# A change to a kernel

A Trainium2 kernel in raw Bass. Each change is traced through the code before it is run; then its result is given, and at the end why.

## The inputs

From the reference program:

~~~python
kernel_name = 'mk_macaron_d1_jaxref_r4_9a4957'
~~~

The reference program's inputs, by name, type and shape:

~~~text
L0_attn_x: float32 [4, 1024, 256]
L0_attn_ln_w: float32 [256]
L0_attn_ln_b: float32 [256]
L0_attn_W_in: float32 [256, 1120]
L0_attn_conv_w: float32 [4, 1, 544]
L0_attn_conv_b: float32 [544]
L0_attn_A_log: float32 [64]
L0_attn_Dp: float32 [64]
L0_attn_dt_bias: float32 [64]
L0_attn_rms_w: float32 [512]
L0_attn_W_out: float32 [512, 256]
L0_ffn_router_w: float32 [8, 256]
L0_ffn_w1: float32 [8, 256, 512]
L0_ffn_w2: float32 [8, 512, 256]
~~~

## The kernel

This version passes the check below. Parts that the changes do not touch are left out, as marked.

~~~python
import math
from contextlib import ExitStack
import concourse.bass as bass
from concourse import mybir
F32, F16 = mybir.dt.float32, mybir.dt.float16
U32, I32 = mybir.dt.uint32, mybir.dt.int32
ALU = mybir.AluOpType
ACT = mybir.ActivationFunctionType
AX = mybir.AxisListType
ds = bass.ds
P = 128
B, T, D = 4, 1024, 256
E, HID = 8, 512
QT = P // B
NT = B * T // P
KD, KH = D // P, HID // P
CAP = B * T + P
NS = 2 * NT + E
WSCALE = 64.0
EPS = 1e-5
DI, DS_, DC, NH = 512, 16, 4, 64
HP = DI // NH
NB = DI // P
C_ID, C_INC, C_GT, C_BLK, C_HALF, C_QM, C_BM, C_IOTA, C_ECAP, C_TRI, C_TAB = range(11)
STAGE = 2
ARENA = 8 * 1024
CLAMP = -110.0
DOWN = 2.0 ** -20
A_LOG_MAX = 88.0
C_W = [P, P, P, B * DS_, P, QT, B, E, E, 1, NS]
C_OFF = [sum(C_W[:i]) for i in range(len(C_W) + 1)]
V_LNW, V_LNB, V_CW, V_CB, V_RMS, V_DTB, V_DP, V_AL = range(8)
V_W = [KD, KD, (NB + 1) * DC, NB + 1, NB, NH, NH, NH]
V_OFF = [sum(V_W[:i]) for i in range(len(V_W) + 1)]
RUN = dict.fromkeys(("var", "rstd", "count_ps", "pad", "table", "slots"), 1)
# ... lines 36 to 40 left out
TABLE_STEPS = 43
class Chain:
    def __init__(self, eng, sem, per_tile, before=0):
        self.eng, self.sem, self.per, self.before = eng, sem, per_tile, before
    def at(self, tile):
        self.base, self.n = tile * self.per + self.before * self.per, 0
    def link(self, ins):
        self.n += 1
        ins.then_inc(self.sem, 1)
        self.eng.wait_ge(self.sem, self.base + self.n)
    def done(self):
        assert self.n == self.per, (self.n, self.per)
def build(nc, a, out):
    with ExitStack() as ctx:
        def sb(name, shape, dt=F32):
            return ctx.enter_context(nc.sbuf_tensor(name, shape, dt))
        def sem(name):
            return ctx.enter_context(nc.semaphore(name))
        banks = [ctx.enter_context(nc.psum_tensor(f"bank{i}", [P, 512], F32)) for i in range(8)]
        X = sb("X", [P, NT * D])
# ... lines 61 to 65 left out
        def const(i, n=None):
            return cst[:, C_OFF[i]:C_OFF[i] + (n or C_W[i])]
# ... lines 68 to 73 left out
        disp = nc.dram_tensor("disp", (E * CAP, 2 * D), F16, kind="Internal").ap()
        yrows = nc.dram_tensor("yrows", (NS * P, D), F32, kind="Internal").ap()
        arena = sb("arena", [P, ARENA])
        used = [0]
        def carve(cols, dt=F32, rows=P):
            n = cols * (1 if dt != F16 else 0) or cols // 2
            at, used[0] = used[0], used[0] + n
            assert used[0] <= ARENA, used[0]
            v = arena[0:rows, at:at + n]
            return v if dt == F32 else v.bitcast(dt)
# ... lines 84 to 133 left out
        R = [carve(NH * QT) for p in range(2)]
# ... lines 135 to 139 left out
        wo = sb("wo", [P, NB * D])
# ... lines 141 to 145 left out
        U = [sb(f"U{p}", [P, (NB + 1) * B * (QT + DC - 1)]) for p in range(2)]
        cv = sb("cv", [P, (NB + 1) * P])
        th = sb("th", [P, (NB + 1) * P])
# ... lines 149 to 163 left out
        y1 = sb("y1", [P, DI])
        y2 = sb("y2", [P, DI])
        tz = sb("tz", [P, DI])
        gz = [sb(f"gz{p}", [P, DI]) for p in range(2)]
        G = sb("G", [P, DI])
        GT = carve(DI)
# ... lines 170 to 172 left out
        mss = sb("mss", [P, 3])
        s = {}
        def S(name):
            if name not in s:
                s[name] = sem(name)
            return s[name]
        def hold(eng, name):
            eng.sem_inc(S(f"held_{name}"), 1)
        def Xk(k):
            return X[:, ds(k * D, D)] if not isinstance(k, int) else X[:, k * D:(k + 1) * D]
        def row(t, k, n):
            return t[:, ds(k * n, n)]
        xv = a["x"].rearrange("b (k t) d -> k b t d", t=QT)
        ov = out.rearrange("b (k t) d -> k b t d", t=QT)
        NCHUNK = E * KD * HID // 2048
# ... lines 188 to 205 left out
        def split_weights(dve, act):
            n = 0
            for w in (w1, w2):
                for c in range(NCHUNK):
                    hi, lo = (w[h][:, c * 2048:(c + 1) * 2048] for h in "hl")
                    if act:
                        act.wait_ge(S(f"stage_in{n % 2}"), 32 * (n // 2 + 1))
                        act.activation(hi, stage[n % 2][:, :], ACT.Copy, scale=WSCALE).then_inc(S("high_done"), 1)
                    else:
                        dve.wait_ge(S("high_done"), n + 1)
# ... lines 216 to 231 left out
        def pool_rstd(pool, r):
            if r == 0:
                pool.memset(mhalf[:, :], -0.5).then_inc(S("mhalf_set"), 1)
                pool.memset(zrow[:, :], 0.0).then_inc(S("zrow_set"), 1)
            pool.wait_ge(S("mhalf_set"), 1)
            pool.wait_ge(S("var"), 1 + r * RUN["var"])
            pool.tensor_tensor(rstd[:, :], var[:, :], mhalf[:, :], ALU.pow).then_inc(S("rstd"), 1)
# ... lines 239 to 322 left out
        def route_act(act, r):
            if r == 0:
                act.sem_inc(S("drow_free"), 2)
            with act.Fori(0, NT // 2) as i:
                for p in range(2):
                    k = i * 2 + p
                    act.wait_ge(S("xh"), k + 1 + r * RUN["xh"])
                    act.wait_ge(S("drow_free"), k + 1 + r * RUN["drow_free"])
                    act.activation(drow[p][:, 0:D], xh[p][:, :], ACT.Copy).then_inc(S("hi"), 1)
                    act.wait_ge(S("xt_ps"), k + 1 + r * RUN["xt_ps"])
                    act.activation(xT[p][:, :], banks[p][:, 0:D], ACT.Copy).then_inc(S("xt"), 1)
                    act.wait_ge(S("lo"), k + 1 + r * RUN["lo"])
                    act.wait_ge(S("hi"), k + 1 + r * RUN["hi"])
# ... lines 336 to 382 left out
        def experts_sync(sp, r):
            sp.wait_ge(S("padded"), 16 * E + r * RUN["padded"])
            sp.wait_ge(S("table"), 1 + r * RUN["table"])
            if r == 0:
                sp.sem_inc(S("xin_free"), 2)
            with sp.Fori(0, NS // 2) as i:
                for p in range(2):
                    t = i * 2 + p
                    at = sp.value_load(tabi[0:1, ds(t + NS, 1)], min_val=0, max_val=E * CAP - P)
                    sp.wait_ge(S("xin_free"), t + 1 + r * RUN["xin_free"])
                    sp.dma_start(xin[p][:, :], disp[ds(at, P), :]).then_inc(S(f"xin_{p}"), 16)
        def experts_store(pool, r):
            with pool.Fori(0, NS // 2) as i:
                for p in range(2):
                    t = i * 2 + p
                    pool.wait_ge(S("ysb"), t + 1 + r * RUN["ysb"])
                    pool.dma_start(yrows[ds(t * P, P), :], ysb[p][:, :]).then_inc(S(f"yst_{p}"), 16)
        def experts_pe(pe, r):
            pe.wait_ge(S("table"), 1 + r * RUN["table"])
            def turn(i, p, t):
                pe.wait_ge(S(f"xin_{p}"), i * 16 + 16 + r * RUN["xin"])
                pe.wait_ge(S("xth_free"), t + 1 + r * RUN["xth_free"])
                for c in range(4):
                    m = pe.transpose(banks[p].bitcast(F16)[:, c * P:(c + 1) * P], xin[p][:, c * P:(c + 1) * P], ident16)
                m.then_inc(S("turned"), 1)
            def up(p, t):
                e = pe.value_load(tabi[0:1, ds(t, 1)], min_val=0, max_val=E - 1)
                pe.wait_ge(S("xth"), t + 1 + r * RUN["xth"])
                pe.wait_ge(S("h_free"), t + 1 + r * RUN["h_free"])
                for m in range(KH):
                    o = banks[2 + p][:, m * P:(m + 1) * P]
                    for c in range(KD):
                        hi, lo = xTh[p][:, c * P:(c + 1) * P], xTh[p][:, (KD + c) * P:(KD + c + 1) * P]
                        for n, (w, x) in enumerate((("h", hi), ("h", lo), ("l", hi))):
                            mm = pe.matmul(o, w1[w][:, ds(e * (KD * HID) + (c * HID + m * P), P)], x,
                                           start=c == 0 and n == 0, stop=c == KD - 1 and n == 2)
                mm.then_inc(S("up"), 1)
            def down(p, t):
                e = pe.value_load(tabi[0:1, ds(t, 1)], min_val=0, max_val=E - 1)
                pe.wait_ge(S("hl"), t + 1 + r * RUN["hl"])
                pe.wait_ge(S("y_free"), t + 1 + r * RUN["y_free"])
                o = banks[4 + p][:, 0:D]
                for c in range(KH):
                    hi, lo = hh[p][:, c * P:(c + 1) * P], hl[p][:, c * P:(c + 1) * P]
                    for n, (x, w) in enumerate(((hi, "h"), (hi, "l"), (lo, "h"))):
                        mm = pe.matmul(o, x, w2[w][:, ds(e * (KH * D) + c * D, D)],
                                       start=c == 0 and n == 0, stop=c == KH - 1 and n == 2)
                mm.then_inc(S("down"), 1)
# ... lines 431 to 445 left out
        def experts_act(act, r):
            def relu(p, t):
                act.wait_ge(S("up"), t + 1 + r * RUN["up"])
                act.wait_ge(S("hl_free"), t + 1 + r * RUN["hl_free"])
                act.activation(hr[p][:, :], banks[2 + p][:, :], ACT.Relu, scale=1.0 / WSCALE).then_inc(S("hr"), 1)
                act.wait_ge(S("hr"), t + 1 + r * RUN["hr"])
                act.sem_inc(S("h_free"), 1)
                act.wait_ge(S("hh_free"), t + 1 + r * RUN["hh_free"])
                act.activation(hh[p][:, :], hr[p][:, :], ACT.Square).then_inc(S("hh"), 1)
            def yout(p, t, i):
                act.wait_ge(S("down"), t + 1 + r * RUN["down"])
                act.sem_inc(S("hh_free"), 1)
                if not isinstance(i, int) or i:
                    act.wait_ge(S(f"yst_{p}"), i * 16 + r * RUN["yst"])
                act.activation(ysb[p][:, :], banks[4 + p][:, 0:D], ACT.Copy).then_inc(S("ysb"), 1)
                act.wait_ge(S("ysb"), t + 1 + r * RUN["ysb"])
                act.sem_inc(S("y_free"), 1)
# ... lines 463 to 466 left out
            def pair(i):
                relu(1, i * 2 + 1)
                yout(0, i * 2, i)
                relu(0, i * 2 + 2)
                yout(1, i * 2 + 1, i)
# ... lines 472 to 479 left out
            def take(p, t):
                dve.wait_ge(S("turned"), t + 1 + r * RUN["turned"])
                dve.sem_inc(S("xin_free"), 1)
                dve.tensor_copy(xTh[p][:, :], banks[p].bitcast(F16)[:, 0:4 * P]).then_inc(S("xth"), 1)
            def low(p, t):
                dve.wait_ge(S("hr"), t + 1 + r * RUN["hr"])
                dve.sem_inc(S("xth_free"), 1)
                dve.tensor_tensor(hq[p][:, :], hr[p][:, :], hr[p][:, :], ALU.mult).then_inc(S("hq"), 1)
                dve.wait_ge(S("hq"), t + 1 + r * RUN["hq"])
                dve.wait_ge(S("hh"), t + 1 + r * RUN["hh"])
                dve.tensor_tensor(hl[p][:, :], hq[p][:, :], hh[p][:, :], ALU.subtract).then_inc(S("hl"), 1)
                dve.wait_ge(S("hl"), t + 1 + r * RUN["hl"])
                dve.sem_inc(S("hl_free"), 1)
# ... lines 493 to 517 left out
        def combine_dve(dve, r):
            with dve.Fori(0, NT // 2) as i:
                for p in range(2):
                    k = i * 2 + p
                    dve.wait_ge(S(f"yg_{p}"), i * 32 + 32 + r * RUN["yg"])
                    for j in range(2):
                        dve.scalar_tensor_tensor(out=Xk(k), in0=yg[p][j][:, :], scalar=wts[:, ds(k * 2 + j, 1)],
                                                 in1=Xk(k), op0=ALU.mult, op1=ALU.add).then_inc(S("xnew"), 1)
                        dve.wait_ge(S("xnew"), k * 2 + (j + 1) + r * RUN["xnew"])
                    dve.sem_inc(S("yg_free"), 1)
        def vc(i, j=0, n=None):
            return vec[:, V_OFF[i] + j:V_OFF[i] + j + (n or V_W[i])]
        def heads(ap, n):
            return ap.unsqueeze(2).to_broadcast([ap.shape[0], NH, n])
        def by_head(ap):
            return ap.rearrange("p (h e) -> p h e", h=NH)
        def taps(p, lo, n):
            return U[p][:, :].rearrange("p (j b t) -> p j b t", b=B, t=QT + DC - 1)[:, :, :, lo:lo + n]
        def mamba_load(sp):
            for t, name in ((wz, "wz"), (wx, "wx"), (wbc, "wbc"), (wdt, "wdt"), (wo, "wo")):
                sp.dma_start(t[:, :].rearrange("p (c n) -> p c n", n=a[name].shape[1]),
                             a[name].rearrange("(c p) n -> p c n", p=P)).then_inc(S("m_in"), 16)
            sp.dma_start(vec[:, :], a["vectors"]).then_inc(S("m_in"), 16)
        def pipeline(eng, turn):
            turn(-2, "A")
            turn(-1, "AB")
            turn(0, "ABC")
            turn(1, "ABCD")
            with eng.Fori(1, NT // 2 - 1) as n:
                turn(n * 2, "ABCD", 0)
                turn(n * 2 + 1, "ABCD", 1)
            turn(NT - 2, "BCD")
            turn(NT - 1, "CD")
            turn(NT, "D")
        def after(eng, name, count):
            if not isinstance(count, int) or count > 0:
                eng.wait_ge(S(name), count)
        def parity(i, odd):
            return (i if odd is None else odd) % 2
        NTAP = DC * (NB + 1)
        GRP = NH // 4 * QT
        def mamba_dve(dve):
# ... lines 560 to 569 left out
            def combine(k, p):
                ca.at(k)
                dve.wait_ge(S(f"yg_{p}"), k * 16 + (32 - 16 * p))
                for j in range(2):
                    ca.link(dve.scalar_tensor_tensor(out=Xk(k), in0=yg[p][j][:, :], scalar=wts[:, ds(k * 2 + j, 1)],
                                                     in1=Xk(k), op0=ALU.mult, op1=ALU.add))
                dve.sem_inc(S("yg_free"), 1)
                ca.link(dve.bn_stats(ma[:, 0:6], Xk(k)))
                hold(dve, "dve")
                ca.link(dve.bn_aggr(ma[:, 6:8], ma[:, 0:6]))
                dve.tensor_scalar(ma[:, 8:9], ma[:, 7:8], EPS, None, ALU.add).then_inc(S("m_va"), 1)
            def norm(k, p):
                dve.wait_ge(S("m_ra"), k + 1)
                ca.link(dve.tensor_scalar(xm[:, :], Xk(k), ma[:, 6:7], ma[:, 9:10], ALU.subtract, ALU.mult))
                ca.link(dve.bn_stats(mb[:, 0:6], xm[:, :]))
                hold(dve, "dve")
                ca.link(dve.bn_aggr(mb[:, 6:8], mb[:, 0:6]))
                dve.tensor_scalar(mb[:, 8:9], mb[:, 7:8], EPS, None, ALU.add).then_inc(S("m_vb"), 1)
            def norm2(k, p):
                ca.link(dve.tensor_tensor(Xk(k), Xk(k), xm[:, :], ALU.add))
                ca.done()
                dve.wait_ge(S("m_rb"), k + 1)
                dve.tensor_scalar(xn[:, :], xm[:, :], mb[:, 6:7], mb[:, 9:10], ALU.subtract, ALU.mult)\
                    .then_inc(S("m_xn"), 1)
            def dt_in(k, p):
                dve.wait_ge(S("m_dtp"), k + 1)
                dve.tensor_tensor(v, banks[0][:, 2 * P:2 * P + NH], vc(V_DTB), ALU.add).then_inc(S("m_v"), 1)
                dve.wait_ge(S("m_v"), k + 1)
                dve.scalar_tensor_tensor(out=nab, in0=v, scalar=-1.0, in1=v, op0=ALU.mult, op1=ALU.min)\
                    .then_inc(S("m_nab"), 1)
# ... lines 600 to 616 left out
            def conv(k, p):
                dve.wait_ge(S("m_U"), k + 1)
                dve.wait_ge(S("m_hist"), k + 1)
                for c in range(DC):
                    for j in range(NB + 1):
                        o = cv[:, j * P:(j + 1) * P].rearrange("p (b t) -> p b t", t=QT)
                        u = taps(p, c, QT)[:, j]
                        if c == 0:
                            m = dve.tensor_scalar(o, u, vc(V_CW, j * DC, 1), vc(V_CB, j, 1), ALU.mult, ALU.add)
                        else:
                            dve.wait_ge(S("m_tap"), k * NTAP + ((c - 1) * (NB + 1) + j + 1))
                            m = dve.scalar_tensor_tensor(out=o, in0=u, scalar=vc(V_CW, j * DC + c, 1), in1=o,
                                                         op0=ALU.mult, op1=ALU.add)
                        m.then_inc(S("m_tap"), 1)
            def silu(k, p):
                dve.wait_ge(S("m_th"), k + 1)
                cb_.link(dve.scalar_tensor_tensor(out=th[:, :], in0=th[:, :], scalar=1.0, in1=cv[:, :],
                                                  op0=ALU.add, op1=ALU.mult))
                n = B * DS_
                dve.tensor_tensor(bm[:, :], th[0:n, NB * P:], const(C_HALF)[0:n, :], ALU.mult).then_inc(S("m_g"), 1)
                dve.tensor_tensor(cm[p][:, :], th[n:2 * n, NB * P:], const(C_HALF)[n:2 * n, :], ALU.mult)\
                    .then_inc(S("m_g"), 1)
            def cbs(k, p):
                dve.wait_ge(S("m_cbp"), k + 1)
                dve.tensor_copy(bt[p][:, :], banks[2][:, 0:B * DS_])
                cb_.link(dve.tensor_reduce(cbr[:, :], banks[2][:, P:2 * P].rearrange("p (b t) -> p t b", b=B), AX.X, ALU.add))
                dve.tensor_tensor(cb[p][:, :], cbr[:, :], const(C_QM), ALU.mult).then_inc(S("m_cb"), 1)
                dve.wait_ge(S("m_xs"), k + 1)
                cb_.link(dve.tensor_tensor(by_head(dtx[p][:, :]), by_head(xs[p][:, :]), heads(dt_[p][:, :], HP), ALU.mult))
                dve.sem_inc(S("m_dtx"), 1)
                cb_.done()
            def carried(k, p):
                dve.wait_ge(S("m_tz"), k + 1)
                dve.scalar_tensor_tensor(out=gz[p][:, :], in0=tz[:, :], scalar=1.0, in1=banks[3][:, :],
                                         op0=ALU.add, op1=ALU.mult).then_inc(S("m_gz"), 1)
                dve.wait_ge(S("m_ee"), k + 1)
                dve.tensor_tensor(by_head(dtxw[:, :]), by_head(dtx[p][:, :]), heads(ee[:, NH:2 * NH], HP), ALU.mult)\
                    .then_inc(S("m_dtxw"), 1)
                dve.wait_ge(S("m_inter"), k + 1)
                dve.tensor_tensor(by_head(yi[p][:, :]), by_head(banks[7][:, :]), heads(ee[:, 0:NH], HP), ALU.mult)\
                    .then_inc(S("m_yi"), 1)
            def state(k, p):
                dve.wait_ge(S("m_sp"), k + 1)
                dve.wait_ge(S("m_Hd"), k + 1)
                dve.tensor_tensor(Hs[:, :], Hs[:, :], banks[7][0:B * DS_, :], ALU.add).then_inc(S("m_state"), 1)
            def decays(k, p, lo):
                for g in (lo, lo + 1):
                    dve.wait_ge(S("m_L"), k * 4 + (g + 1))
                    u = R[p][:, g * GRP:(g + 1) * GRP].rearrange("p (h t) -> p h t", t=QT)
                    dve.tensor_tensor(u, u, cb[p][:, :].unsqueeze(1).to_broadcast([P, NH // 4, QT]), ALU.mult)\
                        .then_inc(S("m_M"), 1)
            def gate(k, p):
                cd.at(k)
                dve.wait_ge(S("m_t1"), k + 1)
                cd.link(dve.tensor_tensor(yi[p][:, :], yi[p][:, :], xd[:, :], ALU.add))
                dve.tensor_tensor(G[:, :], yi[p][:, :], gz[p][:, :], ALU.mult).then_inc(S("m_G"), 1)
            def finish(k, p):
                dve.wait_ge(S("m_o"), k + 1)
                dve.wait_ge(S("m_rr"), k + 1)
                cd.link(dve.scalar_tensor_tensor(out=Xk(k), in0=banks[3][:, 0:D], scalar=mss[:, 2:3], in1=Xk(k),
                                                 op0=ALU.mult, op1=ALU.add))
                dve.sem_inc(S("m_x"), 1)
                cd.done()
            def turn(i, parts, odd=None):
                p = parity(i, odd)
                if "C" in parts:
                    carried(i, p)
                if "B" in parts:
                    dt_out(i + 1, 1 - p)
                if "C" in parts:
                    state(i, p)
                if "A" in parts:
                    combine(i + 2, p)
                if "C" in parts:
                    decays(i, p, 0)
                if "A" in parts:
                    norm(i + 2, p)
                if "D" in parts:
                    gate(i - 1, 1 - p)
                if "C" in parts:
                    decays(i, p, 2)
                if "A" in parts:
                    norm2(i + 2, p)
                if "B" in parts:
                    conv(i + 1, 1 - p)
                if "D" in parts:
                    finish(i - 1, 1 - p)
                if "A" in parts:
                    dt_in(i + 2, p)
                if "B" in parts:
                    silu(i + 1, 1 - p)
                    cbs(i + 1, 1 - p)
            pipeline(dve, turn)
        def mamba_pool(pool):
            pool.wait_ge(S("m_in"), 16 * 6)
            pool.wait_ge(S("slots"), 1)
            for p in range(2):
                pool.wait_ge(S(f"yst_{p}"), 16 * (NS // 2))
            pool.memset(taps(1, QT, DC - 1), 0.0).then_inc(S("m_hist_set"), 1)
            pool.sem_inc(S("yg_free"), 2)
            def gather(k, p):
                pool.wait_ge(S("yg_free"), k + 1)
                hold(pool, "pool")
                pool.tensor_copy(gi[p][:, :], row(slots, k, 2)).then_inc(S("gi"), 1)
                pool.wait_ge(S("gi"), k + 1)
                hold(pool, "pool")
                for j in range(2):
                    pool.indirect_dma_start(yg[p][j][:, :], None, yrows,
                                            bass.IndirectOffsetOnAxis(ap=gi[p][:, j:j + 1], axis=0))\
                        .then_inc(S(f"yg_{p}"), 16)
            def power(sem_in, sem_out, ap_in, ap_out, k):
                pool.wait_ge(S(sem_in), k + 1)
                hold(pool, "pool")
                pool.tensor_tensor(ap_out, ap_in, mhalf[:, 0:1], ALU.pow).then_inc(S(sem_out), 1)
            def history(k, p):
                pool.wait_ge(S("m_U"), k) if not isinstance(k, int) or k else pool.wait_ge(S("m_hist_set"), 1)
                after(pool, "m_tap", (k - 1) * NTAP)
                hold(pool, "pool")
                for j in range(NB + 1):
                    m = pool.tensor_copy(taps(p, 0, DC - 1)[:, j], taps(1 - p, QT, DC - 1)[:, j])
                m.then_inc(S("m_hist"), 1)
            def exponents(k, p):
                pool.wait_ge(S("m_a"), k + 1)
                after(pool, "m_intra", (k - 1) * 2)
                hold(pool, "pool")
                for g in range(4):
                    n = NH // 8
                    pairs = a_[p][:, (g // 2) * (NH // 2):(g // 2 + 1) * (NH // 2)].rearrange("p (x r) -> p r x", x=2)
                    pool.tensor_tensor(R[p][:, g * GRP:(g + 1) * GRP].rearrange("p (r x t) -> p r x t", x=2, t=QT),
                                       pairs[:, g % 2 * n:(g % 2 + 1) * n].unsqueeze(3).to_broadcast([P, n, 2, QT]),
                                       const(C_QM).unsqueeze(1).unsqueeze(1).to_broadcast([P, n, 2, QT]), ALU.mult)\
                        .then_inc(S("m_R"), 1)
            def state(k, p):
                pool.wait_ge(S("m_yi"), k + 1)
                hold(pool, "pool")
                pool.tensor_tensor(by_head(Hs[:, :]), by_head(Hs[:, :]), heads(dd[:, :], HP), ALU.mult)\
                    .then_inc(S("m_Hd"), 1)
            def skip_path(k, p):
                after(pool, "m_G", k)
                hold(pool, "pool")
                pool.tensor_tensor(by_head(xd[:, :]), by_head(xs[p][:, :]), heads(vc(V_DP), HP), ALU.mult)\
                    .then_inc(S("m_xd"), 1)
                pool.wait_ge(S("m_xd"), k + 1)
                pool.wait_ge(S("m_y2"), k * (16 * NMOVE) + 16 * NMOVE)
                hold(pool, "pool")
                pool.tensor_tensor(xd[:, :], xd[:, :], y2[:, :], ALU.add).then_inc(S("m_t1"), 1)
            def rms(k, p):
                pool.wait_ge(S("m_ss"), k + 1)
                hold(pool, "pool")
                pool.tensor_scalar(mss[:, 1:2], mss[:, 0:1], 1.0 / DI, 4.0 * EPS, ALU.mult, ALU.add)\
                    .then_inc(S("m_ms"), 1)
                power("m_ms", "m_rr", mss[:, 1:2], mss[:, 2:3], k)
            def turn(i, parts, odd=None):
                p = parity(i, odd)
                if "A" in parts:
                    gather(i + 2, p)
                if "C" in parts:
                    state(i, p)
                if "A" in parts:
                    power("m_va", "m_ra", ma[:, 8:9], ma[:, 9:10], i + 2)
                if "B" in parts:
                    exponents(i + 1, 1 - p)
                if "D" in parts:
                    skip_path(i - 1, 1 - p)
                if "A" in parts:
                    power("m_vb", "m_rb", mb[:, 8:9], mb[:, 9:10], i + 2)
                    history(i + 2, p)
                if "D" in parts:
                    rms(i - 1, 1 - p)
            pipeline(pool, turn)
        NMOVE = B * 4
        def mamba_sync(sp):
            def move(k):
                sp.wait_ge(S("m_y1"), k + 1)
                after(sp, "m_t1", k)
                for j in range(4):
                    for b in range(B):
                        sp.dma_start(y2[b * QT:(b + 1) * QT, j * P:(j + 1) * P], y1[j * QT:(j + 1) * QT, b * P:(b + 1) * P])\
                            .then_inc(S("m_y2"), 16)
            move(0)
            with sp.Fori(1, NT) as k:
                move(k)
        def mamba_act(act):
            act.wait_ge(S("m_in"), 16 * 6)
            act.wait_ge(S("m_alog"), 1)
            act.activation(negA[:, :], negA[:, :], ACT.Exp).then_inc(S("m_expA"), 1)
            def normed(k, p):
                act.wait_ge(S("m_xT"), k + 1)
                for c in range(KD):
                    m = act.activation(xnT[p][:, c * P:(c + 1) * P], banks[0][:, c * P:(c + 1) * P], ACT.Identity,
                                       scale=vc(V_LNW, c, 1), bias=vc(V_LNB, c, 1))
                m.then_inc(S("m_xnT"), 1)
            def channels(k, p):
                act.wait_ge(S("m_up"), k + 1)
                act.activation(taps(p, DC - 1, QT)[:, 0:NB], banks[1][:, :].rearrange("p (j b t) -> p j b t", b=B, t=QT),
                               ACT.Copy).then_inc(S("m_U1"), 1)
                act.activation(taps(p, DC - 1, QT)[:, NB], banks[2][:, 0:P].rearrange("p (b t) -> p b t", t=QT),
                               ACT.Copy).then_inc(S("m_U"), 1)
            def turn(i, parts, odd=None):
                p = parity(i, odd)
                if "B" in parts:
                    act.wait_ge(S("m_nab"), i + 2)
                    act.activation(dv[:, 2 * NH:3 * NH], dv[:, NH:2 * NH], ACT.Exp).then_inc(S("m_e"), 1)
                if "C" in parts:
                    act.wait_ge(S("m_z"), i + 1)
                    act.activation(tz[:, :], banks[3][:, :], ACT.Tanh, scale=0.5).then_inc(S("m_tz"), 1)
                    act.wait_ge(S("m_ep"), i + 1)
                    act.activation(ee[:, :], banks[0][:, 0:2 * NH], ACT.Exp)
                    act.activation(dd[:, :], banks[0][0:B * DS_, 2 * NH:3 * NH], ACT.Exp).then_inc(S("m_ee"), 1)
                    for g in range(4):
                        act.wait_ge(S("m_Lp"), i * 4 + (g + 1))
                        act.activation(R[p][:, g * GRP:(g + 1) * GRP], banks[4 + g % 2][:, :], ACT.Exp)\
                            .then_inc(S("m_L"), 1)
                        if g == 1:
                            act.wait_ge(S("m_dtx"), i + 1)
                            after(act, "m_intra", i * 2)
                            for b in range(B):
                                m = act.activation(bd.rearrange("p (h b e) -> p h b e", b=B, e=HP)[:, :, b, :],
                                                   by_head(dtx[p][:, :]), ACT.Copy, scale=const(C_BM)[:, b:b + 1])
                            m.then_inc(S("m_bd"), 1)
                if "D" in parts:
                    act.wait_ge(S("m_G"), i)
                    act.activation(tz[:, :], G[:, :], ACT.Square, accum_out=mss[:, 0:1]).then_inc(S("m_ss"), 1)
                    act.wait_ge(S("m_GTp"), i)
                    for j in range(NB):
                        m = act.activation(GT[:, j * P:(j + 1) * P], banks[1][:, j * P:(j + 1) * P], ACT.Copy,
                                           scale=vc(V_RMS, j, 1))
                    m.then_inc(S("m_GT"), 1)
                if "A" in parts:
                    normed(i + 2, p)
                    channels(i + 2, p)
                if "C" in parts:
                    after(act, "m_y2", i * (16 * NMOVE))
                    for g in range(2):
                        act.wait_ge(S("m_intra"), i * 2 + (g + 1))
                        for n in range(2):
                            for x in range(2):
                                j = 2 * g + x
                                o = y1[j * QT:(j + 1) * QT, :].rearrange("t (b r e) -> t r b e", b=B, e=HP)
                                u = banks[6 + n][j * QT:(j + 1) * QT, :].rearrange("t (r x b e) -> t r x b e", x=2, b=B, e=HP)
                                m = act.activation(o[:, n * 8:(n + 1) * 8], u[:, :, x], ACT.Copy)
                    m.then_inc(S("m_y1"), 1)
                if "B" in parts:
                    act.wait_ge(S("m_tap"), (i + 2) * NTAP)
                    act.activation(th[:, :], cv[:, :], ACT.Tanh, scale=0.5).then_inc(S("m_th"), 1)
                    act.wait_ge(S("m_xsp"), i + 2)
                    after(act, "m_xd", i)
                    act.activation(xs[1 - p][:, :], banks[4][:, :], ACT.Copy, scale=0.5).then_inc(S("m_xs"), 1)
            pipeline(act, turn)
        def mamba_pe(pe):
            pe.wait_ge(S("m_in"), 16 * 6)
            def proj(o, w, n, lo, xp, tokens_first):
                for c in range(KD):
                    x = xnT[xp][:, c * P:(c + 1) * P]
                    ww = w[:, c * n + lo:c * n + lo + (n if tokens_first else P)]
                    m = pe.matmul(o, x if tokens_first else ww, ww if tokens_first else x, start=c == 0, stop=c == KD - 1)
                return m
            def gate_in(k, p):
                after(pe, "m_x", k - 1)
                proj(banks[3][:, :], wz, DI, 0, p, True).then_inc(S("m_z"), 1)
            def sums(k, p):
                pe.wait_ge(S("m_a"), k + 1)
                if not (isinstance(k, int) and k == NT - 1):
                    pe.wait_ge(S("m_v"), k + 2)
                pe.matmul(banks[0][:, 0:NH], const(C_INC), a_[p][:, :], start=True, stop=True)
                pe.matmul(banks[0][:, NH:2 * NH], const(C_GT), a_[p][:, :], start=True, stop=True)
                pe.matmul(banks[0][0:B * DS_, 2 * NH:3 * NH], const(C_BLK), a_[p][:, :], start=True, stop=True)\
                    .then_inc(S("m_ep"), 1)
            def inter(k, p):
                pe.wait_ge(S("m_state"), k + 1)
                after(pe, "m_y1", k)
                pe.matmul(banks[7][:, :], cm[p][:, :], Hs[:, :], start=True, stop=True).then_inc(S("m_inter"), 1)
            def decays(k, p, gs):
                for g in gs:
                    pe.wait_ge(S("m_R"), k * 4 + (g + 1))
                    if g >= 2:
                        pe.wait_ge(S("m_L"), k * 4 + (g - 1))
                    elif g == 0:
                        pe.wait_ge(S("m_xs"), k + 1)
                    pe.matmul(banks[4 + g % 2][:, :], const(C_GT), R[p][:, g * GRP:(g + 1) * GRP], start=True, stop=True)\
                        .then_inc(S("m_Lp"), 1)
            def state(k, p):
                pe.wait_ge(S("m_yi"), k + 1)
                pe.wait_ge(S("m_dtxw"), k + 1)
                pe.matmul(banks[7][0:B * DS_, :], bt[p][:, :], dtxw[:, :], start=True, stop=True).then_inc(S("m_sp"), 1)
            def intra(k, p, g):
                if g == 0:
                    pe.wait_ge(S("m_bd"), k + 1)
                    pe.wait_ge(S("m_state"), k + 2)
                    after(pe, "m_y1", k)
                pe.wait_ge(S("m_M"), k * 4 + (2 * g + 2))
                mv_ = R[p].rearrange("p (g r c) -> p g r c", g=2, c=2 * QT)
                bv = bd.rearrange("p (g x r c) -> p g r x c", g=2, x=2, c=B * HP)
                for r in range(NH // 4):
                    n, c = r // 8, r % 8
                    m = pe.matmul(banks[6 + n][2 * g * QT:2 * (g + 1) * QT, c * 64:(c + 1) * 64], mv_[:, g, r], bv[:, g, r],
                                  start=True, stop=True)
                m.then_inc(S("m_intra"), 1)
            def turned_gate(k, p):
                pe.wait_ge(S("m_G"), k + 1)
                if not (isinstance(k, int) and k >= NT - 2):
                    pe.wait_ge(S("m_U1"), k + 3)
                for j in range(NB):
                    m = pe.transpose(banks[1][:, j * P:(j + 1) * P], G[:, j * P:(j + 1) * P], ident)
                m.then_inc(S("m_GTp"), 1)
            def project_out(k, p):
                pe.wait_ge(S("m_GT"), k + 1)
                if not (isinstance(k, int) and k == NT - 1):
                    pe.wait_ge(S("m_gz"), k + 2)
                for j in range(NB):
                    m = pe.matmul(banks[3][:, 0:D], GT[:, j * P:(j + 1) * P], wo[:, j * D:(j + 1) * D],
                                  start=j == 0, stop=j == NB - 1)
                m.then_inc(S("m_o"), 1)
            def turned_norm(k, p):
                pe.wait_ge(S("m_xn"), k + 1)
                after(pe, "m_ee", k - 1)
                for c in range(KD):
                    m = pe.transpose(banks[0][:, c * P:(c + 1) * P], xn[:, c * P:(c + 1) * P], ident)
                m.then_inc(S("m_xT"), 1)
            def project_in(k, p):
                pe.wait_ge(S("m_xnT"), k + 1)
                proj(banks[0][:, 2 * P:2 * P + NH], wdt, NH, 0, p, True).then_inc(S("m_dtp"), 1)
                after(pe, "m_cb", k - 1)
                proj(banks[2][:, 0:P], wbc, P, 0, p, False)
                after(pe, "m_GT", k - 2)
                for j in range(NB):
                    m = proj(banks[1][:, j * P:(j + 1) * P], wx, DI, j * P, p, False)
                m.then_inc(S("m_up"), 1)
            def turned_channels(k, p):
                pe.wait_ge(S("m_g"), k * 2 + 2)
                after(pe, "m_L", k * 4)
                for j in range(NB):
                    m = pe.transpose(banks[4][:, j * P:(j + 1) * P], th[:, j * P:(j + 1) * P], ident)
                m.then_inc(S("m_xsp"), 1)
                n = B * DS_
                if not (isinstance(k, int) and k == NT - 1):
                    pe.wait_ge(S("m_U"), k + 2)
                pe.matmul(banks[2][:, P:2 * P], bm[:, :], cm[p][:, :], start=True, stop=True)
                pe.transpose(banks[2][:, 0:n], bm[:, :], ident[0:n, 0:n]).then_inc(S("m_cbp"), 1)
            def turn(i, parts, odd=None):
                p = parity(i, odd)
                if "C" in parts:
                    gate_in(i, p)
                    sums(i, p)
                    inter(i, p)
                    decays(i, p, (0, 1))
                    state(i, p)
                    decays(i, p, (2, 3))
                if "D" in parts:
                    turned_gate(i - 1, 1 - p)
                if "A" in parts:
                    turned_norm(i + 2, p)
                if "C" in parts:
                    intra(i, p, 0)
                if "D" in parts:
                    project_out(i - 1, 1 - p)
                if "A" in parts:
                    project_in(i + 2, p)
                if "C" in parts:
                    intra(i, p, 1)
                if "B" in parts:
                    turned_channels(i + 1, 1 - p)
            pipeline(pe, turn)
        def store_out(sp, r):
            for g in range(4):
                n = NT // 4
                sp.wait_ge(S("xnew"), 2 * n * (g + 1)) if STAGE > 1 else sp.wait_ge(S("m_x"), n * (g + 1))
                for b in range(B):
                    sp.dma_start(out[b].rearrange("(k t) d -> t k d", t=QT)[:, g * n:(g + 1) * n, :],
                                 X[b * QT:(b + 1) * QT, g * n * D:(g + 1) * n * D].rearrange("t (k d) -> t k d", d=D))\
                        .then_inc(S("stored"), 16)
            sp.wait_ge(S("stored"), 16 * B * 4)
        block = ctx.enter_context(nc.Block())
        @block.sync
        def _(sp):
            sync_load(sp)
            mamba_load(sp)
            experts_sync(sp, 0)
            mamba_sync(sp)
            if STAGE > 1:
                experts_sync(sp, 1)
            store_out(sp, 1)
        @block.scalar
        def _(act):
            split_weights(None, act)
            route_act(act, 0)
            experts_act(act, 0)
            mamba_act(act)
            if STAGE > 1:
                route_act(act, 1)
                experts_act(act, 1)
        @block.gpsimd
        def _(pool):
            pool_rstd(pool, 0)
            route_pool(pool, 0)
            experts_store(pool, 0)
            mamba_pool(pool)
            if STAGE > 1:
                pool_rstd(pool, 1)
                route_pool(pool, 1)
                experts_store(pool, 1)
                combine_pool(pool, 1)
        @block.vector
        def _(dve):
            dve.wait_ge(S("x_in"), 16 * B)
            stats(dve, 0)
            split_weights(dve, None)
            route_dve(dve, 0)
            experts_dve(dve, 0)
            mamba_dve(dve)
            if STAGE > 1:
                stats(dve, 1)
                route_dve(dve, 1)
                experts_dve(dve, 1)
                combine_dve(dve, 1)
        @block.tensor
        def _(pe):
            route_pe(pe, 0)
            experts_pe(pe, 0)
            mamba_pe(pe)
            if STAGE > 1:
                route_pe(pe, 1)
                experts_pe(pe, 1)
# ... lines 1040 to 1044 left out
    parts = {
        C_ID: p == q,
        C_INC: same & (p <= q),
        C_GT: same & (p > q),
        C_BLK: p // QT == (np.arange(B * DS_)[None, :] // DS_),
        C_HALF: 0.5 * (p % (B * DS_) // DS_ == q // QT),
# ... lines 1051 to 1060 left out
def kernel(**inputs):
# ... lines 1062 to 1066 left out
    W = g["attn_W_in"]
    channels = np.concatenate([np.arange(DI), DI + np.arange(2 * DS_).reshape(2, 1, DS_).repeat(B, 1).ravel()])
# ... lines 1069 to 1082 left out
    a = {k: nc.dram_tensor(f"in_{k}", v.shape, mybir.dt.from_np(v.dtype), kind="ExternalInput").ap()
         for k, v in arrays.items()}
    out = nc.dram_tensor("out", (B, T, D), F32, kind="ExternalOutput").ap()
# ... lines 1086 to 1089 left out
~~~

## The check

Each version is built for the chip and then run in the instruction-level simulator with its race detector on. The run must end, and the outputs must be finite and agree with the reference within bounds. A version can fail by a data race, a semaphore race, a deadlock, NaN or inf, wrong values, a read of memory that it has not written, or a refusal by the build. The simulator fills memory that was never written with NaN and refuses most reads of bytes that still belong to an earlier tile.

## Change 1, to the kernel above

~~~diff
--- before.py
+++ after.py
@@ -645,10 +645,11 @@
                 cb_.link(dve.tensor_tensor(by_head(dtx[p][:, :]), by_head(xs[p][:, :]), heads(dt_[p][:, :], HP), ALU.mult))
                 dve.sem_inc(S("m_dtx"), 1)
                 cb_.done()
-            def carried(k, p):
+            def gate_in(k, p):
                 dve.wait_ge(S("m_tz"), k + 1)
                 dve.scalar_tensor_tensor(out=gz[p][:, :], in0=tz[:, :], scalar=1.0, in1=banks[3][:, :],
                                          op0=ALU.add, op1=ALU.mult).then_inc(S("m_gz"), 1)
+            def carried(k, p):
                 dve.wait_ge(S("m_ee"), k + 1)
                 dve.tensor_tensor(by_head(dtxw[:, :]), by_head(dtx[p][:, :]), heads(ee[:, NH:2 * NH], HP), ALU.mult)\
                     .then_inc(S("m_dtxw"), 1)
@@ -673,7 +674,7 @@
             def finish(k, p):
                 dve.wait_ge(S("m_o"), k + 1)
                 dve.wait_ge(S("m_rr"), k + 1)
-                cd.link(dve.scalar_tensor_tensor(out=Xk(k), in0=banks[3][:, 0:D], scalar=mss[:, 2:3], in1=Xk(k),
+                cd.link(dve.scalar_tensor_tensor(out=Xk(k), in0=banks[5][:, 0:D], scalar=mss[:, 2:3], in1=Xk(k),
                                                  op0=ALU.mult, op1=ALU.add))
                 dve.sem_inc(S("m_x"), 1)
                 cd.done()
@@ -691,21 +692,23 @@
                     decays(i, p, 0)
                 if "A" in parts:
                     norm(i + 2, p)
-                if "D" in parts:
-                    gate(i - 1, 1 - p)
                 if "C" in parts:
                     decays(i, p, 2)
                 if "A" in parts:
                     norm2(i + 2, p)
+                if "C" in parts:
+                    gate_in(i, p)
                 if "B" in parts:
                     conv(i + 1, 1 - p)
                 if "D" in parts:
-                    finish(i - 1, 1 - p)
+                    gate(i - 1, 1 - p)
                 if "A" in parts:
                     dt_in(i + 2, p)
                 if "B" in parts:
                     silu(i + 1, 1 - p)
                     cbs(i + 1, 1 - p)
+                if "D" in parts:
+                    finish(i - 1, 1 - p)
             pipeline(dve, turn)
         def mamba_pool(pool):
             pool.wait_ge(S("m_in"), 16 * 6)
@@ -776,20 +779,20 @@
                     power("m_va", "m_ra", ma[:, 8:9], ma[:, 9:10], i + 2)
                 if "B" in parts:
                     exponents(i + 1, 1 - p)
-                if "D" in parts:
-                    skip_path(i - 1, 1 - p)
                 if "A" in parts:
                     power("m_vb", "m_rb", mb[:, 8:9], mb[:, 9:10], i + 2)
                     history(i + 2, p)
                 if "D" in parts:
+                    skip_path(i - 1, 1 - p)
                     rms(i - 1, 1 - p)
             pipeline(pool, turn)
         NMOVE = B * 4
         def mamba_sync(sp):
             def move(k):
-                sp.wait_ge(S("m_y1"), k + 1)
                 after(sp, "m_t1", k)
                 for j in range(4):
+                    if j % 2 == 0:
+                        sp.wait_ge(S("m_y1"), k * 2 + (j // 2 + 1))
                     for b in range(B):
                         sp.dma_start(y2[b * QT:(b + 1) * QT, j * P:(j + 1) * P], y1[j * QT:(j + 1) * QT, b * P:(b + 1) * P])\
                             .then_inc(S("m_y2"), 16)
@@ -812,14 +815,22 @@
                                ACT.Copy).then_inc(S("m_U1"), 1)
                 act.activation(taps(p, DC - 1, QT)[:, NB], banks[2][:, 0:P].rearrange("p (b t) -> p b t", t=QT),
                                ACT.Copy).then_inc(S("m_U"), 1)
+            def out_of_heads(k, p, g):
+                after(act, "m_y2", k * (16 * NMOVE))
+                act.wait_ge(S("m_intra"), k * 2 + (g + 1))
+                for n in range(2):
+                    for x in range(2):
+                        j = 2 * g + x
+                        o = y1[j * QT:(j + 1) * QT, :].rearrange("t (b r e) -> t r b e", b=B, e=HP)
+                        u = banks[6 + n][j * QT:(j + 1) * QT, :].rearrange("t (r x b e) -> t r x b e", x=2, b=B, e=HP)
+                        m = act.activation(o[:, n * 8:(n + 1) * 8], u[:, :, x], ACT.Copy)
+                m.then_inc(S("m_y1"), 1)
             def turn(i, parts, odd=None):
                 p = parity(i, odd)
                 if "B" in parts:
                     act.wait_ge(S("m_nab"), i + 2)
                     act.activation(dv[:, 2 * NH:3 * NH], dv[:, NH:2 * NH], ACT.Exp).then_inc(S("m_e"), 1)
                 if "C" in parts:
-                    act.wait_ge(S("m_z"), i + 1)
-                    act.activation(tz[:, :], banks[3][:, :], ACT.Tanh, scale=0.5).then_inc(S("m_tz"), 1)
                     act.wait_ge(S("m_ep"), i + 1)
                     act.activation(ee[:, :], banks[0][:, 0:2 * NH], ACT.Exp)
                     act.activation(dd[:, :], banks[0][0:B * DS_, 2 * NH:3 * NH], ACT.Exp).then_inc(S("m_ee"), 1)
@@ -834,6 +845,19 @@
                                 m = act.activation(bd.rearrange("p (h b e) -> p h b e", b=B, e=HP)[:, :, b, :],
                                                    by_head(dtx[p][:, :]), ACT.Copy, scale=const(C_BM)[:, b:b + 1])
                             m.then_inc(S("m_bd"), 1)
+                    act.wait_ge(S("m_z"), i + 1)
+                    act.activation(tz[:, :], banks[3][:, :], ACT.Tanh, scale=0.5).then_inc(S("m_tz"), 1)
+                if "A" in parts:
+                    normed(i + 2, p)
+                if "C" in parts:
+                    out_of_heads(i, p, 0)
+                if "A" in parts:
+                    channels(i + 2, p)
+                if "C" in parts:
+                    out_of_heads(i, p, 1)
+                if "B" in parts:
+                    act.wait_ge(S("m_tap"), (i + 2) * NTAP)
+                    act.activation(th[:, :], cv[:, :], ACT.Tanh, scale=0.5).then_inc(S("m_th"), 1)
                 if "D" in parts:
                     act.wait_ge(S("m_G"), i)
                     act.activation(tz[:, :], G[:, :], ACT.Square, accum_out=mss[:, 0:1]).then_inc(S("m_ss"), 1)
@@ -842,23 +866,7 @@
                         m = act.activation(GT[:, j * P:(j + 1) * P], banks[1][:, j * P:(j + 1) * P], ACT.Copy,
                                            scale=vc(V_RMS, j, 1))
                     m.then_inc(S("m_GT"), 1)
-                if "A" in parts:
-                    normed(i + 2, p)
-                    channels(i + 2, p)
-                if "C" in parts:
-                    after(act, "m_y2", i * (16 * NMOVE))
-                    for g in range(2):
-                        act.wait_ge(S("m_intra"), i * 2 + (g + 1))
-                        for n in range(2):
-                            for x in range(2):
-                                j = 2 * g + x
-                                o = y1[j * QT:(j + 1) * QT, :].rearrange("t (b r e) -> t r b e", b=B, e=HP)
-                                u = banks[6 + n][j * QT:(j + 1) * QT, :].rearrange("t (r x b e) -> t r x b e", x=2, b=B, e=HP)
-                                m = act.activation(o[:, n * 8:(n + 1) * 8], u[:, :, x], ACT.Copy)
-                    m.then_inc(S("m_y1"), 1)
                 if "B" in parts:
-                    act.wait_ge(S("m_tap"), (i + 2) * NTAP)
-                    act.activation(th[:, :], cv[:, :], ACT.Tanh, scale=0.5).then_inc(S("m_th"), 1)
                     act.wait_ge(S("m_xsp"), i + 2)
                     after(act, "m_xd", i)
                     act.activation(xs[1 - p][:, :], banks[4][:, :], ACT.Copy, scale=0.5).then_inc(S("m_xs"), 1)
@@ -872,7 +880,7 @@
                     m = pe.matmul(o, x if tokens_first else ww, ww if tokens_first else x, start=c == 0, stop=c == KD - 1)
                 return m
             def gate_in(k, p):
-                after(pe, "m_x", k - 1)
+                after(pe, "m_gz", k)
                 proj(banks[3][:, :], wz, DI, 0, p, True).then_inc(S("m_z"), 1)
             def sums(k, p):
                 pe.wait_ge(S("m_a"), k + 1)
@@ -884,7 +892,7 @@
                     .then_inc(S("m_ep"), 1)
             def inter(k, p):
                 pe.wait_ge(S("m_state"), k + 1)
-                after(pe, "m_y1", k)
+                after(pe, "m_y1", k * 2)
                 pe.matmul(banks[7][:, :], cm[p][:, :], Hs[:, :], start=True, stop=True).then_inc(S("m_inter"), 1)
             def decays(k, p, gs):
                 for g in gs:
@@ -893,6 +901,8 @@
                         pe.wait_ge(S("m_L"), k * 4 + (g - 1))
                     elif g == 0:
                         pe.wait_ge(S("m_xs"), k + 1)
+                    else:
+                        after(pe, "m_x", k - 1)
                     pe.matmul(banks[4 + g % 2][:, :], const(C_GT), R[p][:, g * GRP:(g + 1) * GRP], start=True, stop=True)\
                         .then_inc(S("m_Lp"), 1)
             def state(k, p):
@@ -903,7 +913,7 @@
                 if g == 0:
                     pe.wait_ge(S("m_bd"), k + 1)
                     pe.wait_ge(S("m_state"), k + 2)
-                    after(pe, "m_y1", k)
+                    after(pe, "m_y1", k * 2)
                 pe.wait_ge(S("m_M"), k * 4 + (2 * g + 2))
                 mv_ = R[p].rearrange("p (g r c) -> p g r c", g=2, c=2 * QT)
                 bv = bd.rearrange("p (g x r c) -> p g r x c", g=2, x=2, c=B * HP)
@@ -922,9 +932,9 @@
             def project_out(k, p):
                 pe.wait_ge(S("m_GT"), k + 1)
                 if not (isinstance(k, int) and k == NT - 1):
-                    pe.wait_ge(S("m_gz"), k + 2)
+                    pe.wait_ge(S("m_L"), k * 4 + 8)
                 for j in range(NB):
-                    m = pe.matmul(banks[3][:, 0:D], GT[:, j * P:(j + 1) * P], wo[:, j * D:(j + 1) * D],
+                    m = pe.matmul(banks[5][:, 0:D], GT[:, j * P:(j + 1) * P], wo[:, j * D:(j + 1) * D],
                                   start=j == 0, stop=j == NB - 1)
                 m.then_inc(S("m_o"), 1)
             def turned_norm(k, p):
@@ -938,7 +948,8 @@
                 proj(banks[0][:, 2 * P:2 * P + NH], wdt, NH, 0, p, True).then_inc(S("m_dtp"), 1)
                 after(pe, "m_cb", k - 1)
                 proj(banks[2][:, 0:P], wbc, P, 0, p, False)
-                after(pe, "m_GT", k - 2)
+                after(pe, "m_GT", k - 3)
+                after(pe, "m_U1", k)
                 for j in range(NB):
                     m = proj(banks[1][:, j * P:(j + 1) * P], wx, DI, j * P, p, False)
                 m.then_inc(S("m_up"), 1)
@@ -956,26 +967,26 @@
             def turn(i, parts, odd=None):
                 p = parity(i, odd)
                 if "C" in parts:
-                    gate_in(i, p)
                     sums(i, p)
                     inter(i, p)
                     decays(i, p, (0, 1))
                     state(i, p)
                     decays(i, p, (2, 3))
+                    gate_in(i, p)
+                if "A" in parts:
+                    turned_norm(i + 2, p)
+                if "C" in parts:
+                    intra(i, p, 0)
+                if "A" in parts:
+                    project_in(i + 2, p)
+                if "C" in parts:
+                    intra(i, p, 1)
                 if "D" in parts:
                     turned_gate(i - 1, 1 - p)
-                if "A" in parts:
-                    turned_norm(i + 2, p)
-                if "C" in parts:
-                    intra(i, p, 0)
+                if "B" in parts:
+                    turned_channels(i + 1, 1 - p)
                 if "D" in parts:
                     project_out(i - 1, 1 - p)
-                if "A" in parts:
-                    project_in(i + 2, p)
-                if "C" in parts:
-                    intra(i, p, 1)
-                if "B" in parts:
-                    turned_channels(i + 1, 1 - p)
             pipeline(pe, turn)
         def store_out(sp, r):
             for g in range(4):
~~~

### Trace

Step 1. The hunks, in order.
- DVE: `carried` is split. A new `gate_in` holds the `m_tz` wait and the `gz[p]` product, which reads `tz` and bank 3.
- DVE `finish` reads `banks[5]` in place of `banks[3]`.
- DVE `turn`: `gate_in(i)` comes after `norm2`, `gate(i-1)` moves behind `conv(i+1)`, and `finish(i-1)` goes last.
- Pool `turn`: `skip_path(i-1)` moves behind `history(i+2)`.
- SP `move`: waits for `m_y1` per half, two counts per tile.
- ACT: `out_of_heads` is factored out and increments `m_y1` per group. The `tz` Tanh goes behind the L loop. `channels(i+2)` sits between the two groups. The `th` Tanh comes before the Square/GT block.
- PE `gate_in`: waits for `m_gz` k. `inter` and `intra`: `m_y1` k*2. `decays`: waits for `m_x` k-1 when g is 1, in the else arm. `project_out`: bank 5, waits for `m_L` k*4+8. `project_in`: `m_GT` k-3 and `m_U1` k.
- PE `turn`: `gate_in` after the decays, `turned_gate(i-1)` after `project_in(i+2)` and `intra(i,1)`, and `project_out` last.

Step 2. Does bank 3 stay ordered? Its only writer is now `proj(banks[3][:, :], wz, ...)`. Its readers are the Tanh (ACT) and DVE `gate_in`, which itself waits for `m_tz`. `after(pe, "m_gz", k)` for tile k needs tiles 0..k-1 to be read. At k=1 it needs 1, which follows both reads of tile 0. That line closes it.

Step 3. Bank 5. Writers are `decays` g=1 and g=3 and `project_out`; readers are the ACT Exp and `finish`. The else arm is reached only by g=1 (g>=2 and g==0 are taken earlier). For tile i it waits for `m_x` >= i-1, so `finish` of tiles 0..i-2 is done; `project_out(i-2)` was issued in PE turn i-1, the latest before it. `project_out(i-1)` waits for `m_L` (i-1)*4+8 = 4i+4, all four Exps of tile i. At i=1 that is 8. In the last turn, k=31 skips the wait, but `project_out(30)` already needed 128. Ordered.

Step 4. `tz`, `gz`, `G`. The ACT Square overwrites `tz` after `m_G` >= i. On DVE, `gate_in(i)` precedes `gate(i-1)`; is its read of `tz` finished? `gate` has its own linked instruction and its `m_G` increment comes later on the strict FIFO that the Trainium skill's TensorE page gives for DVE, so the read lies before it. `gate(i-1)` overwrites `G` only after `finish(i-2)`, which waits for `m_o` and `m_rr`; those follow the GT transposes and the Square. `gz[p]` alternates by parity. No fault here.

Step 5. `m_y1` counting. ACT adds 2 per tile; SP waits for 2k+1 before j=0 and 2k+2 before j=2. Group 0 writes rows of j=0,1, group 1 those of j=2,3, matching the halves. PE waits for 2k. `out_of_heads(k)` waits for `m_y2` >= 256k, 16 moves of 16 each, so `y1` is free. All counters agree.

Step 6. Is there a cycle? In turn i, PE `turned_gate(i-1)` needs `m_G`. DVE `gate(i-1)` needs `gate_in(i)`, so `m_tz`, which ACT gives after the L loop. It also needs `conv(i+1)`, so `m_U` i+2 and `m_hist` i+2 from turn i-1, and `m_t1` i from pool. Pool `skip_path(i-1)` stands behind `history(i+2)`, which needs `m_U` i+2 and `m_tap` (i+1)*NTAP, both from turn i-1. ACT `th` needs `m_tap` from `conv(i+1)`, its GT copy needs `m_GTp`, and `xs` needs `m_xsp`; PE issues `turned_gate` and `turned_channels` in that same order. `finish` comes last on DVE and `project_out` last on PE. No loop is visible.

Step 7. Bank 1 has two users: `project_in(k)`, read by `channels(k)` (`m_U1`), and `turned_gate(k)`, read by the GT copy (`m_GT`). For the forward direction, `project_in(i+2)` waits for `m_GT` i-1, so the GT copies of tiles 0..i-2 are done; the latest earlier `turned_gate` is i-2. It also waits for `m_U1` i+2, covering tiles 0..i+1. Ordered.

Step 8. The other direction: `turned_gate(i-1)` now follows `project_in(i+2)`. Its wait is unchanged: `pe.wait_ge(S("m_U1"), k + 3)`. At turn 1, k=0 and the wait is for 3, meaning `channels` of tiles 0, 1, 2. But `project_in(3)` has just written bank 1 in the same turn, and its reader, `channels(3)`, brings `m_U1` to 4. `project_in(3)` already waited for 3, so the later wait holds nothing. In a middle turn, i=10: k=9, wait 12, while tile 12's copy makes it 13. The last A turn, i=29: k=28, wait 31, copy 32.

Step 9. Does another path order the `channels(i+2)` read of `banks[1]` before `m = pe.transpose(banks[1][:, j * P:(j + 1) * P], ...)`? Between them PE waits in `intra(i,1)` for `m_M` 4i+4, given by DVE `decays(i,2)` from `m_L`; ACT raises `m_L` before `channels(i+2)`. `turned_gate` waits for `m_G` i: DVE `gate(i-1)` rests on `m_tz` of tile i (before `channels` on ACT), on `conv(i+1)` with `m_U` i+2 (tile i+1), and on `m_t1` of tile i-1, whose pool predecessors reach `m_U` i+2 at most. DVE `dt_in(i+2)` comes after `gate`. The wait that does name tile i+2, `pe.wait_ge(S("m_U"), k + 2)` in `turned_channels`, equals i+3 but is issued after the transposes. Nothing orders the pair.

Step 10. How does it show? ACT may be in `out_of_heads(i,0)`, four activations, before it starts `channels(i+2)`, while PE runs `intra(i,1)` and then transposes into the same bank and all quadrants. The Trainium skill's PSUM page says that TensorE writing while ScalarE reads one bank and quadrant is a collision and is not arbitrated. If the write lands wholly first, U would take G's transposes, giving wrong values. As an unordered pair it is a race from turn 1 onwards.

Step 11. Remaining places. `xs[1-p]` is overwritten after `m_xd` i, still ahead of nothing that needs it. `th` is rewritten after `m_xsp` of the prior turn and `m_tap`. Bodies of `dt_out` and the expert parts are left out; the finding does not rest on them.

Step 12. Weighing: the one fault found is on bank 1, certain as a missing order on every schedule, first met in turn 1. Wrong values would be only its consequence, and no deadlock was found ahead of it. The forecast is a data race between the ACT read in `channels` and the PE transposes in `turned_gate`.

Verdict before the run: it fails with a data race (chance of passing: 4 in 100).

### Result

The version failed with a data race.

~~~text
PsumBankConflict: PSUM bank conflict (core 0): PE WRITE(bank1) and the earlier Activation READ(bank1) both use PSUM bank 1, partitions 0-31, and nothing orders them: the earlier instruction is Activation instruction #377 and engine PE is only synchronized with Activation instructions through #372.
Prior Instruction I-510 : ACT Activation wait:S[m_up]>=4 out=[dt.float32@U1_set+3:[[700, 128], [35, 16], [1, 32]]] in=[dt.float32@bank1_set:[[512, 128], [1, 512]], 0, 1, 0] func=ActivationFunctionType.Copy  update:S[m_U1]++1
Current Instruction I-4504 :  PE Matmult wait:S[m_U1]>=3 out=[dt.float32@bank1_set:[[512, 128], [1, 128]]] in=[dt.float32@cst_set:[[701, 128], [1, 128]], dt.float32@G_set:[[512, 128], [1, 128]]] start_tensor_calc=True stop_tensor_calc=True is_transpose=True tile_size=(128, 128) tile_position=(0, 0) 
~~~

## Trying a fix

Step 8 found it: `S[m_U1]>=3` on the PE transpose is k + 3 at k=0, while the ACT read updates `m_U1` after `S[m_up]>=4`, so it is `channels(3)` and brings the count to 4. A repair must wait for k + 4 and skip it from k = NT - 3.

~~~diff
--- before.py
+++ after.py
@@ -925,6 +925,6 @@
             def turned_gate(k, p):
                 pe.wait_ge(S("m_G"), k + 1)
-                if not (isinstance(k, int) and k >= NT - 2):
-                    pe.wait_ge(S("m_U1"), k + 3)
+                if not (isinstance(k, int) and k >= NT - 3):
+                    pe.wait_ge(S("m_U1"), k + 4)
                 for j in range(NB):
                     m = pe.transpose(banks[1][:, j * P:(j + 1) * P], G[:, j * P:(j + 1) * P], ident)
~~~

In turn i the wait becomes i + 3, so the bank 1 read in `channels(i+2)` ends before the transposes. ACT reaches that read without waiting for `turned_gate(i-1)`, so no cycle appears. The loop's last k is 28 and waits for 32, the full count; k = 29 would need 33 and is skipped, safely, since PE has already seen 32. The main risk is a second race in the large reorder; bank 5, `tz` and the `m_y2` counts hold on recount. Chance of passing: 87 in 100.

The patched version passed the check.

The run confirms that waiting for k + 4 orders the bank 1 pair and that exempting k = 29 leaves no missing order that the simulator sees; the patched version was not run on a chip. The patch cures the fault. The attempt's "must" is too strong: any order that puts the copy in `channels(i+2)` before these transposes, without closing a cycle, would serve this pair. The patch gives up the unordered overlap of these transposes with the copy in `channels(i+2)`, and keeps the reordering. The bank 5, `tz` and `m_y2` hunks passed together, and no run tested one of them alone.

## Why change 1 failed

In the passing kernel `turned_gate(i - 1, 1 - p)` stood before `project_in(i + 2, p)` on PE, so i+2 copies covered the bank's last occupant.

The deciding rule, in the message and the Trainium skill's PSUM page, is that two engines may not use one bank and quadrant unordered. A chip would be exposed to an error or wrong data (not run).

The trace in hindsight. The forecast was right. Step 8 decided it, and step 9 rightly found that the wait naming tile i+2 comes only after the transposes. Step 9 did not list `m_xnT`, likely the latest order and the source of #372, but that signal precedes `channels(3)` on ACT and alters nothing. The pass of the patched version supports steps 2, 3, 5 and 6 on bank 3, bank 5, the `m_y1` counts and the absence of a cycle, in the simulator.

To carry over. When software-pipelined stages sharing a PSUM bank are reordered on the writing engine, recount each kept wait against the tile now occupying the bank: moving a writer past another stage can shift the needed count by one.
